# A change to a kernel

A Trainium2 kernel in raw Bass. Each change is traced through the code before it is run; then its result is given, and at the end why.

## The inputs

From the reference program:

~~~python
kernel_name = 'mk_flamingo_gated_d2_seqx_r8_0499d4'
~~~

The reference program's inputs, by name, type and shape:

~~~text
x: float32 [16, 64, 128]
ctx_1024: float32 [16, 64, 128]
g_xattn: float32 [2]
g_ffn: float32 [2]
L0_xattn_Wq: float32 [1024, 128]
L0_xattn_bq: float32 [1024]
L0_xattn_Wk: float32 [1024, 128]
L0_xattn_bk: float32 [1024]
L0_xattn_Wv: float32 [1024, 128]
L0_xattn_bv: float32 [1024]
L0_xattn_Wo: float32 [128, 1024]
L0_xattn_bo: float32 [128]
L0_ffn_w_gate: float32 [128, 8]
L0_ffn_w_g: float32 [8, 128, 176]
L0_ffn_w_u: float32 [8, 128, 176]
L0_ffn_w_d: float32 [8, 176, 128]
L1_xattn_Wq: float32 [128, 128]
L1_xattn_bq: float32 [128]
L1_xattn_Wk: float32 [128, 128]
L1_xattn_bk: float32 [128]
L1_xattn_Wv: float32 [128, 128]
L1_xattn_bv: float32 [128]
L1_ffn_w_q: float32 [1024, 128]
L1_ffn_w_k: float32 [256, 128]
L1_ffn_w_v: float32 [256, 128]
L1_ffn_w_o: float32 [128, 1024]
L1_ffn_g1: float32 [128]
L1_ffn_g2: float32 [128]
L1_ffn_w_gate: float32 [8, 128]
L1_ffn_w1: float32 [8, 448, 128]
L1_ffn_w3: float32 [8, 448, 128]
L1_ffn_w2: float32 [8, 128, 448]
~~~

## The kernel

This version passes the check below. Parts that the changes do not touch are left out, as marked.

~~~python
from contextlib import ExitStack
import numpy as np
import concourse.bass as bass
from concourse import mybir
F32 = mybir.dt.float32
F32R = mybir.dt.float32r
BF16 = mybir.dt.bfloat16
ALU = mybir.AluOpType
ACT = mybir.ActivationFunctionType
AX = mybir.AxisListType.X
P = 128
B, S, D = 16, 64, 128
TOK = B * S
NT = TOK // P
HALF = TOK // 2
E = 8
HP0 = 8
HP1 = 4
M0 = 11
PAIRS = 4
MT = 7
QMAX = 15.0
MAGIC = 1.5 * 2.0 ** 23
LN_EPS = 1e-5
C_ID, C_CAU, C_BLK, C_COS, C_SIN, C_COSK, C_SINK, C_REV, C_END = (
# ... lines 26 to 28 left out
WST = 3 * P + 2
def build(nc, cst_d, vec_d, x_d, ctx_d, w0_d, wo0_d, sel0_d, sel1_d, gu0_d, d0_d, wx_d, wl_d, wm_d, out_d):
    with ExitStack() as ctx:
        def sb(name, shape, dt=F32):
            return ctx.enter_context(nc.sbuf_tensor(name, shape, dt))
        def sem(name):
            return ctx.enter_context(nc.semaphore(name))
        ps = ctx.enter_context(nc.psum_tensor("ps", [P, 8, 512], F32))
# ... lines 37 to 41 left out
        tg = sb("tg", [P, 4])
        wg_h = sb("wg_h", [P, 2 * E], F32R)
        wg_l = sb("wg_l", [P, 2 * E], F32R)
        half = sb("half", [P, NT])
# ... lines 46 to 50 left out
        x_tok = sb("x_tok", [P, NT, D])
        nrm = sb("nrm", [P, NT, D])
        hs = sb("hs", [P, NT, D])
        xh = sb("xh", [P, TOK], F32R)
        xl = sb("xl", [P, TOK], F32R)
# ... lines 56 to 58 left out
        bst = sb("bst", [P, NT, 6])
        bmv = sb("bmv", [P, NT, 2])
        ve = sb("ve", [P, NT])
        rs = sb("rs", [P, NT])
        wst = sb("wst", [P, WST])
        w_h = sb("w_h", [P, 3 * P], F32R)
# ... lines 65 to 83 left out
        g_h = sb("g_h", [E, TOK], F32R)
        g_l = sb("g_l", [E, TOK], F32R)
        gu_st = sb("gu_st", [P, 2 * P])
        gu_h = sb("gu_h", [P, 2 * P], F32R)
        gu_l = sb("gu_l", [P, 2 * P], F32R)
        d_st = sb("d_st", [P, D])
        act = sb("act", [P, 2, 512])
        hid1 = sb("hid1", [P, 2, 512])
        hid = sb("hid", [P, 2, 512])
# ... lines 93 to 117 left out
        def bank(n):
            return ps[:, n, :]
        s = {n: sem(n) for n in (
            "cst_in", "vec_in", "x_in", "ctx_in", "wo0_in", "sel_in", "w0_in", "gu_in", "d_in", "wx_in", "wl_in",
            "wm_in", "scr_in", "stored",
            "pool_set", "tanh_done", "dve_set", "hi_set", "lo_set",
            "dve_step", "ve_ready", "rstd_ready", "nrm_ready", "turned", "xh_ready", "xl_ready",
# ... lines 125 to 136 left out
        def mm3(out, a_h, a_l, b_h, b_l, start=True, stop=True):
            nc.tensor.matmul(out, a_h, b_h, start=start, stop=False, skip_group_check=True)
            nc.tensor.matmul(out, a_h, b_l, start=False, stop=False, skip_group_check=True)
            return nc.tensor.matmul(out, a_l, b_h, start=False, stop=stop, skip_group_check=True)
        def mm2(out, a, b_h, b_l):
            nc.tensor.matmul(out, a, b_h, start=True, stop=False, skip_group_check=True)
            return nc.tensor.matmul(out, a, b_l, start=False, stop=True, skip_group_check=True)
        def per_group(t, n, w, sl=slice(None)):
            return t.unsqueeze(2).to_broadcast([P, n, w])
        def of_batches(t, b):
            return t.rearrange("p a (t b q) -> p a t b q", b=2, q=S)[:, :, :, b, :]
        block = ctx.enter_context(nc.Block())
        @block.sync
        def _(sp):
            sp.dma_start(x_tok[:], x_d).then_inc(s["x_in"], 16)
            sp.dma_start(cst[:], cst_d).then_inc(s["cst_in"], 16)
            sp.dma_start(cT[:], ctx_d).then_inc(s["ctx_in"], 16)
            sp.dma_start(vec[:], vec_d).then_inc(s["vec_in"], 16)
            sp.dma_start(wst[:], w0_d[0]).then_inc(s["w0_in"], 16)
            sp.wait_ge(s["a_w_l"], 1)
            sp.wait_ge(s["a_act"], 2)
            sp.wait_ge(s["a_dve"], 2)
            sp.dma_start(wst[:], w0_d[1]).then_inc(s["w0_in"], 16)
            sp.dma_start(wo0[:], wo0_d).then_inc(s["wo0_in"], 16)
            sp.dma_start(sel0[:], sel0_d).then_inc(s["sel_in"], 16)
            sp.dma_start(sel1[:], sel1_d).then_inc(s["sel_in"], 16)
            sp.dma_start(wx_st[:], wx_d).then_inc(s["wx_in"], 16)
            sp.dma_start(gu_st[:], gu0_d[0]).then_inc(s["gu_in"], 16)
            sp.dma_start(d_st[:], d0_d[0]).then_inc(s["d_in"], 16)
            sp.dma_start(st[:, 0:20, :], wl_d).then_inc(s["wl_in"], 16)
            with sp.Fori(0, HP0 - 1) as j:
                sp.wait_ge(s["a_w_l"], j + 2)
                sp.wait_ge(s["a_act"], 3 * j + 5)
                sp.wait_ge(s["a_dve"], 3 * j + 5)
                sp.dma_start(wst[:], w0_d[bass.ds(j + 2, 1)].rearrange("n p c -> (n p) c")).then_inc(s["w0_in"], 16)
            with sp.Fori(0, M0 - 1) as m:
                sp.wait_ge(s["f_w_l"], m + 1)
                sp.dma_start(gu_st[:], gu0_d[bass.ds(m + 1, 1)].rearrange("n p c -> (n p) c")).then_inc(s["gu_in"], 16)
                sp.wait_ge(s["f_down"], 2 * m + 2)
                sp.dma_start(d_st[:], d0_d[bass.ds(m + 1, 1)].rearrange("n p c -> (n p) c")).then_inc(s["d_in"], 16)
            sp.wait_ge(s["q_stats"], 1)
            sp.dma_start(wscR[0:64, :], wsc[64:128, :]).then_inc(s["scr_in"], 16)
            sp.dma_start(wscR[64:128, :], wsc[0:64, :]).then_inc(s["scr_in"], 16)
            for p in range(PAIRS):
                if p == 0:
                    sp.wait_ge(s["a_out"], O_L1 + 4 * HP1)
                else:
                    sp.wait_ge(s["m_turn"], 5 * p)
                sp.dma_start(st[:, 0:21, :], wm_d[p]).then_inc(s["wm_in"], 16)
            sp.wait_ge(s["x_new"], 5)
            sp.dma_start(out_d, x_tok[:]).then_inc(s["stored"], 16)
            sp.wait_ge(s["stored"], 16)
        @block.gpsimd
        def _(pool):
            nc.gpsimd.memset(qbd[:], 0.0)
            nc.gpsimd.memset(half[:], -0.5)
            nc.gpsimd.memset(magic[:], MAGIC).then_inc(s["pool_set"], 1)
            pool.wait_ge(s["pool_set"], 1)
            def rstd(k):
                pool.wait_ge(s["ve_ready"], k + 1)
                nc.gpsimd.tensor_tensor(rs[:], ve[:], half[:], ALU.pow).then_inc(s["rstd_ready"], 1)
            def normalise(n, c, nb, w):
                pool.wait_ge(s["a_den"], n + c + 1)
                pr = prob[:, c, :].rearrange("p (b k) -> p b k", k=w)
                nc.gpsimd.tensor_tensor(pr, pr, per_group(rden[:, nb * c:nb * (c + 1)], nb, w),
                                        ALU.mult).then_inc(s["a_norm"], 1)
# ... lines 203 to 259 left out
        def _(sc):
# ... lines 261 to 267 left out
            def turn_hi(k, scale=1.0):
                for c in range(2):
                    sc.wait_ge(s["turned"], 2 * k + c + 1)
                    nc.scalar.activation(xh[:, 512 * c:512 * c + 512], bank(4 + c), ACT.Copy,
                                         scale=scale).then_inc(s["xh_ready"], 1)
            def exps(n, scale):
                for c in range(2):
                    sc.wait_ge(s["a_sub"], n + c + 1)
                    nc.scalar.activation(prob[:, c, :], prob[:, c, :], ACT.Exp, scale=scale).then_inc(s["a_exp"], 1)
            def attT_copy(n):
                sc.wait_ge(s["a_attT"], 2 * n + 1)
                nc.scalar.activation(attT[:, 0:4, :], bank(4).rearrange("p (t q) -> p t q", q=P),
                                     ACT.Copy).then_inc(s["a_attT_act"], 1)
            def queries_in(n):
                sc.wait_ge(s["a_proj"], n)
                for h in range(2):
                    r = slice(64 * h, 64 * h + 64)
                    ins = nc.scalar.activation(qbd[r, 0:8, h, :], ps[r, 2, :].rearrange("p (b q) -> p b q", q=S),
                                               ACT.Identity, bias=wst[r, 3 * P:3 * P + 1])
                ins.then_inc(s["a_act"], 1)
            def keys_in(n):
                sc.wait_ge(s["a_proj"], n)
                nc.scalar.activation(kT[:, 0, 0:512], bank(2), ACT.Identity,
                                     bias=wst[:, 3 * P + 1:3 * P + 2]).then_inc(s["a_act"], 1)
            turn_hi(0)
            sc.wait_ge(s["pool_set"], 1)
            queries_in(1)
            keys_in(3)
            def pair_step(j, first, last):
                if not first:
                    attT_copy(j - 1)
                exps(2 * j, 0.125)
                if not first:
                    sc.wait_ge(s["a_out"], 2 * j - 1)
                    nc.scalar.activation(of_batches(big[:, bass.ds(j - 1, 1), :], 0), ps[:, 6:7, :].rearrange(
                        "p a (t q) -> p a t q", q=S), ACT.Copy).then_inc(s["a_out_act"], 1)
                sc.wait_ge(s["w0_in"], 16 * j + 32)
                sc.wait_ge(s["a_proj"], 6 * j + 4)
                nc.scalar.activation(w_h[:], wst[:, 0:3 * P], ACT.Copy).then_inc(s["a_w_h"], 1)
                sc.wait_ge(s["a_proj"], 6 * j + 5)
                nc.scalar.activation(v_sb[:, 0:4, :], bank(2).rearrange("p (t d) -> p t d", d=P),
                                     ACT.Copy).then_inc(s["a_act"], 1)
                if not last:
                    queries_in(6 * j + 7)
                    keys_in(6 * j + 9)
# ... lines 313 to 320 left out
            def y_first(k, n_ready, src, bias=None):
                sc.wait_ge(s["y_ready"], n_ready)
                if bias is None:
                    nc.scalar.activation(yT[:, 0:512], src, ACT.Copy).then_inc(s["yT_act"], 1)
                else:
                    nc.scalar.activation(yT[:, 0:512], src, ACT.Identity, bias=bias).then_inc(s["yT_act"], 1)
            sc.wait_ge(s["yc_ready"], 1)
            y_first(0, 1, bank(0), yc[:])
            sc.wait_ge(s["gu_in"], 16)
            nc.scalar.activation(gu_h[:], gu_st[:], ACT.Copy).then_inc(s["f_w_h"], 1)
            turn_hi(1)
            sc.wait_ge(s["g_sub"], 1)
            nc.scalar.activation(gp[:], gp[:], ACT.Exp).then_inc(s["g_exp"], 1)
            def gate_rows(k):
                for c in range(2):
                    sc.wait_ge(s["gT"], 2 * k + c + 1)
                    nc.scalar.activation(g_h[:, 512 * c:512 * c + 512], ps[0:E, 4 + c, :],
                                         ACT.Copy).then_inc(s["g_h_ready"], 1)
            def expert_step(m, first, last):
                for c in range(2):
                    sc.wait_ge(s["f_gu"], 2 * m + c + 1)
                    if not first:
                        sc.wait_ge(s["f_h1"], 2 * m + c - 1)
                    nc.scalar.activation(act[:, c, :], bank(c), ACT.Silu).then_inc(s["f_act"], 1)
                    if c == 0 and not last:
                        sc.wait_ge(s["gu_in"], 16 * m + 32)
                        sc.wait_ge(s["f_gu"], 2 * m + 2)
                        nc.scalar.activation(gu_h[:], gu_st[:], ACT.Copy).then_inc(s["f_w_h"], 1)
            gate_rows(0)
            expert_step(0, True, False)
            with sc.Fori(1, M0 - 1) as m:
                expert_step(m, False, False)
            expert_step(M0 - 1, False, True)
            sc.wait_ge(s["f_down"], 2 * M0 - 1)
            nc.scalar.activation(yT[:, 0:512], bank(6), ACT.Copy).then_inc(s["yT_act"], 1)
            sc.wait_ge(s["wx_in"], 16)
# ... lines 357 to 413 left out
            def m_prep(p):
                sc.wait_ge(s["m_stats"], p + 1)
                for g in range(21):
                    nc.scalar.activation(st[:, g, :], st[:, g, :], ACT.Identity, scale=qrs[:, g:g + 1],
                                         bias=magic[:]).then_inc(s["m_round"], 1)
# ... lines 419 to 447 left out
        def _(pe):
            T = nc.tensor
            def turn_norm(k):
                pe.wait_ge(s["nrm_ready"], k + 1)
                for c in range(2):
                    for t in range(4):
                        ins = T.transpose(ps[:, 4 + c, P * t:P * t + P], nrm[:, 4 * c + t, :], ident)
                    ins.then_inc(s["turned"], 1)
            def turn_back(k, src=None):
                src = yT if src is None else src
                for c in range(2):
                    if k < 4:
                        pe.wait_ge(s["yT_act" if c == 0 else "yT_dve"], k + 1)
                    for t in range(4):
                        o = 512 * c + P * t
                        ins = T.transpose(ps[:, 2 + c, P * t:P * t + P], src[:, o:o + P], ident)
                    ins.then_inc(s["back"], 1)
# ... lines 465 to 468 left out
            def project(i, out_bank, w0, src_h, src_l, c):
                return mm3(bank(out_bank), w_h[:, w0:w0 + P], w_l[:, w0:w0 + P],
                           src_h[:, 512 * c:512 * c + 512], src_l[:, 512 * c:512 * c + 512])
# ... lines 472 to 519 left out
            def pair_step(j, first, last):
                if not first:
                    turn_probs(j - 1)
                pe.wait_ge(s["a_act"], 3 * j + 2)
                pe.wait_ge(s["a_dve"], 3 * j + 2)
                scores(2 * j if not first else 0, lambda b: qbd[:, b, :, :], lambda b: kT[:, 0, S * b:S * b + S],
                       caub[:], 8, S)
                if not first:
                    values0(j - 1, first=False) if not PEEL_SECOND else None
                pe.wait_ge(s["a_w_l"], j + 2)
                for c in range(2):
                    pe.wait_ge(s["a_act" if c == 0 else "a_dve"], 3 * j + 2)
                    for t in range(4):
                        o = 512 * c + P * t
                        ins = mm3(ps[:, 2 + c, P * t:P * t + P], ch[:, o:o + P], cl[:, o:o + P],
                                  w_h[:, 2 * P:3 * P], w_l[:, 2 * P:3 * P])
                    ins.then_inc(s["a_proj"], 1)
                if not last:
                    q_and_k_next(j)
# ... lines 539 to 543 left out
            PEEL_SECOND = False
# ... lines 545 to 564 left out
            def gate_logits(k):
                pe.wait_ge(s["xl_ready"], 2 * (4 if k else 1) + 2)
                for t in range(NT):
                    ins = mm3(ps[:, 6, E * t:E * t + E], xh[:, P * t:P * t + P], xl[:, P * t:P * t + P],
                              wg_h[:, E * k:E * k + E], wg_l[:, E * k:E * k + E])
                ins.then_inc(s["logits"], 1)
            def gates_turned(k):
                pe.wait_ge(s["gates"], k + 1)
                for c in range(2):
                    for t in range(4):
                        ins = T.transpose(ps[0:E, 4 + c, P * t:P * t + P], lg[:, 4 * c + t, :], ident)
                    ins.then_inc(s["gT"], 1)
            def gate_up(m, first):
                pe.wait_ge(s["f_w_l"], m + 1)
                for c in range(2):
                    if not first:
                        pe.wait_ge(s["f_act"], 2 * m + c - 1)
                        pe.wait_ge(s["f_h1"], 2 * m + c - 1)
                    x0, x1 = xh[:, 512 * c:512 * c + 512], xl[:, 512 * c:512 * c + 512]
                    mm3(bank(c), gu_h[:, 0:P], gu_l[:, 0:P], x0, x1)
                    mm3(bank(2 + c), gu_h[:, P:2 * P], gu_l[:, P:2 * P], x0, x1).then_inc(s["f_gu"], 1)
            def expert_step(m, first, last):
                pe.wait_ge(s["f_sel"], m + 1)
                for c in range(2):
                    if not first:
                        pe.wait_ge(s["f_hid"], 2 * m + c - 1)
                    mm2(bank(4 + c), selr0[:], g_h[:, 512 * c:512 * c + 512],
                        g_l[:, 512 * c:512 * c + 512]).then_inc(s["f_gate"], 1)
                if not last:
                    gate_up(m + 1, False)
                pe.wait_ge(s["d_in"], 16 * m + 16)
                for c in range(2):
                    pe.wait_ge(s["f_hid"], 2 * m + c + 1)
                    T.matmul(bank(6 + c), d_st[:], hid[:, c, :], start=first, stop=last,
                             skip_group_check=True).then_inc(s["f_down"], 1)
            turn_norm(1)
            gate_logits(0)
            gate_up(0, True)
            gates_turned(0)
            pe.wait_ge(s["g_h_ready"], 2)
            pe.wait_ge(s["g_l_ready"], 2)
            expert_step(0, True, False)
            with pe.Fori(1, M0 - 1) as m:
                expert_step(m, False, False)
            expert_step(M0 - 1, False, True)
            turn_back(1)
            turn_norm(2)
            pe.wait_ge(s["xl_ready"], 6)
# ... lines 613 to 637 left out
                    pe.wait_ge(s["q_clip"], 4 * n + t + 1)
                    ins = T.transpose(ps[:, n, P * t:P * t + P], st[:, 4 * n + t, :], ident)
                ins.then_inc(s["w_turn"], 1)
            pe.wait_ge(s["x_new"], 3)
            for n, b in ((2, 2), (3, 6), (4, 7)):
                for t in range(4):
                    pe.wait_ge(s["q_deq"], 4 * (n - 2) + t + 1)
# ... lines 645 to 655 left out
            def rotate(hp):
                for hh in range(2):
                    for c in range(2):
                        n = 4 * hp + 2 * hh + c
                        x0, x1 = xh[:, 512 * c:512 * c + 512], xl[:, 512 * c:512 * c + 512]
                        if n >= 1:
                            pe.wait_ge(s["r_q1"], n)
                        mm2(bank(2), wqT[:, 2 * hp + hh, :], x0, x1).then_inc(s["r_ps"], 1)
                        if n >= 1:
                            pe.wait_ge(s["r_q2"], n)
                        mm2(bank(3), wqR[:, 2 * hp + hh, :], x0, x1).then_inc(s["r_ps"], 1)
# ... lines 667 to 791 left out
        def _(dve):
            V = nc.vector
            steps = [0]
            def step(ins):
                steps[0] += 1
                ins.then_inc(s["dve_step"], 1)
                dve.wait_ge(s["dve_step"], steps[0])
            dve.wait_ge(s["x_in"], 16)
            def norm(k, src, dst, rms, done=None):
                for t in range(NT):
                    ins = V.bn_stats(bst[:, t, :], src[:, t, :])
                step(ins)
                for t in range(NT):
                    ins = V.bn_aggr(bmv[:, t, :], bst[:, t, :])
                step(ins)
                if rms:
                    step(V.tensor_tensor(ve[:], bmv[:, :, 0], bmv[:, :, 0], ALU.mult))
                    V.scalar_tensor_tensor(ve[:], ve[:], LN_EPS, bmv[:, :, 1], ALU.add,
                                           ALU.add).then_inc(s["ve_ready"], 1)
                else:
                    V.tensor_scalar(ve[:], bmv[:, :, 1], LN_EPS, None, ALU.add).then_inc(s["ve_ready"], 1)
                dve.wait_ge(s["rstd_ready"], k + 1)
                for t in range(NT):
                    if rms:
                        ins = V.tensor_scalar(dst[:, t, :], src[:, t, :], rs[:, t:t + 1], None, ALU.mult)
                    else:
                        ins = V.tensor_scalar(dst[:, t, :], src[:, t, :], bmv[:, t, 0:1], rs[:, t:t + 1],
                                              ALU.subtract, ALU.mult)
                if done is None:
                    step(ins)
                else:
                    ins.then_inc(done, 1)
            def turn_lo(k, gain=None):
                for c in range(2):
                    dve.wait_ge(s["xh_ready"], 2 * k + c + 1)
                    o = slice(512 * c, 512 * c + 512)
                    V.scalar_tensor_tensor(xl[:, o], bank(4 + c), 1.0 if gain is None else gain,
                                           xh[:, o].bitcast(F32), ALU.mult, ALU.subtract).then_inc(s["xl_ready"], 1)
            norm(0, x_tok, nrm, False, s["nrm_ready"])
            dve.wait_ge(s["cst_in"], 16)
            V.tensor_copy(idb[:], ident)
            V.tensor_copy(caub[:], cst[:, C_CAU:C_CAU + S])
# ... lines 834 to 839 left out
            def w_lo(n):
                dve.wait_ge(s["a_w_h"], n)
                V.tensor_tensor(w_l[:], wst[:, 0:3 * P], w_h[:].bitcast(F32), ALU.subtract).then_inc(s["a_w_l"], 1)
            def queries_in(n):
                dve.wait_ge(s["a_proj"], n)
                for h in range(2):
                    r = slice(64 * h, 64 * h + 64)
                    ins = V.tensor_scalar(qbd[r, 8:16, h, :], ps[r, 3, :].rearrange("p (b q) -> p b q", q=S),
                                          wst[r, 3 * P:3 * P + 1], None, ALU.add)
                ins.then_inc(s["a_dve"], 1)
            def keys_in(n):
                dve.wait_ge(s["a_proj"], n)
                V.tensor_scalar(kT[:, 0, 512:1024], bank(3), wst[:, 3 * P + 1:3 * P + 2], None,
                                ALU.add).then_inc(s["a_dve"], 1)
# ... lines 854 to 858 left out
            def softmax_in(n, nb, w):
                for c in range(2):
                    dve.wait_ge(s["a_scores"], n + c + 1)
                    sc3 = bank(c).rearrange("p (b k) -> p b k", k=w)
                    m = mx[:, nb * c:nb * c + nb]
                    V.tensor_reduce(m, sc3, AX, ALU.max).then_inc(s["a_max"], 1)
                    dve.wait_ge(s["a_max"], n + c + 1)
                    V.tensor_tensor(prob[:, c, :].rearrange("p (b k) -> p b k", k=w), sc3, per_group(m, nb, w),
                                    ALU.subtract).then_inc(s["a_sub"], 1)
            def softmax_sum(n, c, nb, w):
                dve.wait_ge(s["a_exp"], n + c + 1)
                d = den[:, nb * c:nb * c + nb]
                V.tensor_reduce(d, prob[:, c, :].rearrange("p (b k) -> p b k", k=w), AX, ALU.add).then_inc(s["a_sum"], 1)
                dve.wait_ge(s["a_sum"], n + c + 1)
                V.reciprocal(rden[:, nb * c:nb * c + nb], d).then_inc(s["a_den"], 1)
            def attT_copy(n):
                dve.wait_ge(s["a_attT"], 2 * n + 2)
                V.tensor_copy(attT[:, 4:8, :], bank(5).rearrange("p (t q) -> p t q", q=P)).then_inc(s["a_attT_dve"], 1)
            def pair_step(j, first, last):
                if not first:
                    attT_copy(j - 1)
                softmax_in(2 * j, 8, S)
                if not first:
                    dve.wait_ge(s["a_out"], 2 * j)
                    V.tensor_copy(of_batches(big[:, bass.ds(j - 1, 1), :], 1), ps[:, 7:8, :].rearrange(
                        "p a (t q) -> p a t q", q=S)).then_inc(s["a_out_dve"], 1)
                w_lo(j + 2)
                softmax_sum(2 * j, 0, 8, S)
                dve.wait_ge(s["a_proj"], 6 * j + 6)
                V.tensor_copy(v_sb[:, 4:8, :], bank(3).rearrange("p (t d) -> p t d", d=P)).then_inc(s["a_dve"], 1)
                softmax_sum(2 * j, 1, 8, S)
                if not last:
                    queries_in(6 * j + 8)
                    keys_in(6 * j + 10)
# ... lines 893 to 903 left out
            dve.wait_ge(s["y_ready"], 2)
            V.tensor_scalar(yT[:, 512:1024], bank(1), yc[:], None, ALU.add).then_inc(s["yT_dve"], 1)
            def residual(k, gate):
                for c in range(2):
                    dve.wait_ge(s["back"], 2 * k + c + 1)
                    xx = x_tok[:, 4 * c:4 * c + 4, :]
                    ins = V.scalar_tensor_tensor(xx, bank(2 + c).rearrange("p (t d) -> p t d", d=D),
                                                 tg[:, gate:gate + 1], xx, ALU.mult, ALU.add)
                    if c == 0:
                        step(ins)
                ins.then_inc(s["x_new"], 1)
                dve.wait_ge(s["x_new"], k + 1)
            dve.wait_ge(s["tanh_done"], 1)
            residual(0, 0)
            norm(1, x_tok, nrm, False, s["nrm_ready"])
            dve.wait_ge(s["f_w_h"], 1)
            V.tensor_tensor(gu_l[:], gu_st[:], gu_h[:].bitcast(F32), ALU.subtract).then_inc(s["f_w_l"], 1)
            dve.wait_ge(s["sel_in"], 32)
            V.tensor_copy(selr1[:], sel1[:]).then_inc(s["selr"], 1)
            V.tensor_copy(selr0[:], sel0[:, 0:P]).then_inc(s["f_sel"], 1)
# ... lines 924 to 954 left out
                    V.tensor_tensor(g_l[:, o], ps[0:E, 4 + c, :], g_h[:, o].bitcast(F32),
                                    ALU.subtract).then_inc(s["g_l_ready"], 1)
            gating(0)
            def expert_step(m, first, last):
                for c in range(2):
                    dve.wait_ge(s["f_act"], 2 * m + c + 1)
                    if not first:
                        dve.wait_ge(s["f_hid"], 2 * m + c - 1)
                    V.tensor_tensor(hid1[:, c, :], act[:, c, :], bank(2 + c), ALU.mult).then_inc(s["f_h1"], 1)
                    if c == 0 and not last:
                        dve.wait_ge(s["f_w_h"], m + 2)
                        V.tensor_tensor(gu_l[:], gu_st[:], gu_h[:].bitcast(F32),
                                        ALU.subtract).then_inc(s["f_w_l"], 1)
                for c in range(2):
                    dve.wait_ge(s["f_h1"], 2 * m + c + 1)
                    dve.wait_ge(s["f_gate"], 2 * m + c + 1)
                    if not first:
                        dve.wait_ge(s["f_down"], 2 * m + c - 1)
                    V.tensor_tensor(hid[:, c, :], hid1[:, c, :], bank(4 + c), ALU.mult).then_inc(s["f_hid"], 1)
                if not last:
                    V.tensor_copy(selr0[:], sel0[:, bass.ds((m + 1) * P, P)]).then_inc(s["f_sel"], 1)
            expert_step(0, True, False)
            with dve.Fori(1, M0 - 1) as m:
                expert_step(m, False, False)
            expert_step(M0 - 1, False, True)
            dve.wait_ge(s["f_down"], 2 * M0)
            V.tensor_copy(yT[:, 512:1024], bank(7)).then_inc(s["yT_dve"], 1)
            residual(1, 2)
            norm(2, x_tok, nrm, False, s["nrm_ready"])
            dve.wait_ge(s["hi_set"], 3)
            V.tensor_tensor(wx_l[:], wx_st[:], wx_h[:].bitcast(F32), ALU.subtract).then_inc(s["lo_set"], 1)
            turn_lo(2)
# ... lines 987 to 1013 left out
            def clip(g, sem_out):
                V.tensor_scalar(st[:, g, :], st[:, g, :], qlo[:, g:g + 1], qhi[:, g:g + 1], ALU.max,
                                ALU.min).then_inc(sem_out, 1)
            dve.wait_ge(s["wl_in"], 16)
            quant_stats(20, lambda: V.tensor_copy(wsc[:], qsc[:, 0:8]), s["q_stats"])
            for g in range(20):
                dve.wait_ge(s["q_round"], g + 1)
                clip(g, s["q_clip"])
            residual(2, 1)
            dve.wait_ge(s["w_act"], 2)
            for a in range(2):
                ins = V.tensor_copy(wqR[:, :, 64 * a:64 * a + 64], wqT[:, :, 64 - 64 * a:128 - 64 * a].bitcast(F32))
# ... lines 1026 to 1028 left out
            dve.wait_ge(s["w_turn"], 5)
            V.tensor_copy(woT[:, 4:8, :], bank(7).rearrange("p (t d) -> p t d", d=P)).then_inc(s["w_dve"], 1)
            norm(3, x_tok, hs, False)
            norm(4, hs, nrm, True, s["nrm_ready"])
            turn_lo(3, vec[:, V_G1:V_G1 + 1])
            for t in range(1, NT, 2):
                dve.wait_ge(s["kv_ps"], t + 1)
# ... lines 1036 to 1046 left out
            def rotate(hp):
                for hh in range(2):
                    for c in range(2):
                        n = 4 * hp + 2 * hh + c
                        h = 2 * hp + hh
                        for i, (dst, scale, table, done) in enumerate(((q1s, wsc, cosT, "r_q1"),
                                                                       (q2s, wscR, sinT, "r_q2"))):
                            dve.wait_ge(s["r_ps"], 2 * n + i + 1)
                            if n >= 2:
                                dve.wait_ge(s["r_q"], n - 1)
                            V.scalar_tensor_tensor(dst[:, n % 2, :].rearrange("p (b q) -> p b q", q=S),
                                                   bank(2 + i).rearrange("p (b q) -> p b q", q=S),
                                                   scale[:, h:h + 1], table, ALU.mult, ALU.mult).then_inc(s[done], 1)
            dve.wait_ge(s["scr_in"], 32)
            dve.wait_ge(s["x_new"], 3)
            rotate(0)
            dve.wait_ge(s["q_deq"], 44)
            kk = st[:, 0:32, :].rearrange("p (t g) d -> p t g d", g=4)[:, :, 0:2, :]
# ... lines 1065 to 1102 left out
                if c == 0:
                    step(ins)
            ins.then_inc(s["x_new"], 1)
            dve.wait_ge(s["x_new"], 4)
            norm(5, hs, nrm, True, s["nrm_ready"])
            def m_prep(p):
                dve.wait_ge(s["wm_in"], 16 * p + 16)
                if p > 0:
                    dve.wait_ge(s["m_act"], 2 * MT * p)
                quant_stats(21, lambda: V.tensor_copy(msc[:], qsc[:, 0:2 * MT]), s["m_stats"])
                for g in range(21):
                    dve.wait_ge(s["m_round"], 21 * p + g + 1)
                    clip(g, s["m_clip"])
# ... lines 1116 to 1170 left out
def constants():
# ... lines 1172 to 1182 left out
    c[:, C_COSK:C_COSK + D], c[:, C_SINK:C_SINK + D] = np.tile(cos, (2, 1)), np.tile(sin, (2, 1))
# ... lines 1184 to 1187 left out
def kernel(**inputs):
# ... lines 1189 to 1193 left out
    row = lambda v: np.tile(v[None], (P, 1))
# ... lines 1195 to 1220 left out
    for k in arrays:
        arrays[k] = np.ascontiguousarray(arrays[k])
        args.append(nc.dram_tensor(k + "_dram", arrays[k].shape, F32, kind="ExternalInput").ap())
    args.append(nc.dram_tensor("out_dram", (P, NT, D), F32, kind="ExternalOutput").ap())
# ... lines 1225 to 1229 left out
~~~

## The check

Each version is built for the chip and then run in the instruction-level simulator with its race detector on. The run must end, and the outputs must be finite and agree with the reference within bounds. A version can fail by a data race, a semaphore race, a deadlock, NaN or inf, wrong values, a read of memory that it has not written, or a refusal by the build. The simulator fills memory that was never written with NaN and refuses most reads of bytes that still belong to an earlier tile. The race detector takes semaphore waits and drains, with what follows from them, as order. Queue order serves between TensorE's matmuls and transposes, except in the row-tile case below; on another engine it does not order a compute instruction's write after an earlier compute instruction's read, whatever the distance. It also counts as data races, when nothing orders them, two engines on one PSUM bank and 32-partition quadrant, reads included; two matmuls from different row tiles of one tiling mode into one bank and quadrant; and two Pool instructions in which different Q7 cores both read or both write the same 16 partitions, the cores being counted from each operand's start partition. A wait on an engine's compute instruction covers its earlier compute instructions. Most reads of SBUF or PSUM bytes last written under another tensor's name are refused, padding included.

## Change 1, to the kernel above

~~~diff
--- before.py
+++ after.py
@@ -84,9 +84,9 @@
         g_h = sb("g_h", [E, TOK], F32R)
         g_l = sb("g_l", [E, TOK], F32R)
         gu_st = sb("gu_st", [P, 2 * P])
-        gu_h = sb("gu_h", [P, 2 * P], F32R)
-        gu_l = sb("gu_l", [P, 2 * P], F32R)
-        d_st = sb("d_st", [P, D])
+        gu_h = sb("gu_h", [P, 2, 2 * P], F32R)
+        gu_l = sb("gu_l", [P, 2, 2 * P], F32R)
+        d_st = sb("d_st", [P, 2, D])
         act = sb("act", [P, 2, 512])
         hid1 = sb("hid1", [P, 2, 512])
         hid = sb("hid", [P, 2, 512])
@@ -118,7 +118,7 @@
         def bank(n):
             return ps[:, n, :]
         s = {n: sem(n) for n in (
-            "cst_in", "vec_in", "x_in", "ctx_in", "wo0_in", "sel_in", "w0_in", "gu_in", "d_in", "wx_in", "wl_in",
+            "cst_in", "vec_in", "x_in", "ctx_in", "wo0_in", "sel_in", "w0_in", "gu_in", "d_in0", "d_in1", "wx_in", "wl_in",
             "wm_in", "scr_in", "stored",
             "pool_set", "tanh_done", "dve_set", "hi_set", "lo_set",
             "dve_step", "ve_ready", "rstd_ready", "nrm_ready", "turned", "xh_ready", "xl_ready",
@@ -162,18 +162,28 @@
             sp.dma_start(sel1[:], sel1_d).then_inc(s["sel_in"], 16)
             sp.dma_start(wx_st[:], wx_d).then_inc(s["wx_in"], 16)
             sp.dma_start(gu_st[:], gu0_d[0]).then_inc(s["gu_in"], 16)
-            sp.dma_start(d_st[:], d0_d[0]).then_inc(s["d_in"], 16)
+            for m in range(2):
+                sp.dma_start(d_st[:, m, :], d0_d[m]).then_inc(s[f"d_in{m}"], 16)
             sp.dma_start(st[:, 0:20, :], wl_d).then_inc(s["wl_in"], 16)
             with sp.Fori(0, HP0 - 1) as j:
                 sp.wait_ge(s["a_w_l"], j + 2)
                 sp.wait_ge(s["a_act"], 3 * j + 5)
                 sp.wait_ge(s["a_dve"], 3 * j + 5)
                 sp.dma_start(wst[:], w0_d[bass.ds(j + 2, 1)].rearrange("n p c -> (n p) c")).then_inc(s["w0_in"], 16)
-            with sp.Fori(0, M0 - 1) as m:
-                sp.wait_ge(s["f_w_l"], m + 1)
-                sp.dma_start(gu_st[:], gu0_d[bass.ds(m + 1, 1)].rearrange("n p c -> (n p) c")).then_inc(s["gu_in"], 16)
-                sp.wait_ge(s["f_down"], 2 * m + 2)
-                sp.dma_start(d_st[:], d0_d[bass.ds(m + 1, 1)].rearrange("n p c -> (n p) c")).then_inc(s["d_in"], 16)
+            sp.wait_ge(s["f_w_l"], 1)
+            sp.dma_start(gu_st[:], gu0_d[1]).then_inc(s["gu_in"], 16)
+            with sp.Fori(0, M0 - 3, 2) as m:
+                for u in range(2):
+                    sp.wait_ge(s["f_w_l"], m + u + 2)
+                    sp.dma_start(gu_st[:], gu0_d[bass.ds(m + u + 2, 1)].rearrange("n p c -> (n p) c")).then_inc(
+                        s["gu_in"], 16)
+                    sp.wait_ge(s["f_down"], 2 * (m + u) + 2)
+                    sp.dma_start(d_st[:, u, :], d0_d[bass.ds(m + u + 2, 1)].rearrange("n p c -> (n p) c")).then_inc(
+                        s[f"d_in{u}"], 16)
+            sp.wait_ge(s["f_w_l"], M0 - 1)
+            sp.dma_start(gu_st[:], gu0_d[M0 - 1]).then_inc(s["gu_in"], 16)
+            sp.wait_ge(s["f_down"], 2 * (M0 - 2))
+            sp.dma_start(d_st[:, 0, :], d0_d[M0 - 1]).then_inc(s["d_in0"], 16)
             sp.wait_ge(s["q_stats"], 1)
             sp.dma_start(wscR[0:64, :], wsc[64:128, :]).then_inc(s["scr_in"], 16)
             sp.dma_start(wscR[64:128, :], wsc[0:64, :]).then_inc(s["scr_in"], 16)
@@ -183,7 +193,7 @@
                 else:
                     sp.wait_ge(s["m_turn"], 5 * p)
                 sp.dma_start(st[:, 0:21, :], wm_d[p]).then_inc(s["wm_in"], 16)
-            sp.wait_ge(s["x_new"], 5)
+            sp.wait_ge(s["x_new"], 3)
             sp.dma_start(out_d, x_tok[:]).then_inc(s["stored"], 16)
             sp.wait_ge(s["stored"], 16)
         @block.gpsimd
@@ -193,8 +203,10 @@
             nc.gpsimd.memset(magic[:], MAGIC).then_inc(s["pool_set"], 1)
             pool.wait_ge(s["pool_set"], 1)
             def rstd(k):
-                pool.wait_ge(s["ve_ready"], k + 1)
-                nc.gpsimd.tensor_tensor(rs[:], ve[:], half[:], ALU.pow).then_inc(s["rstd_ready"], 1)
+                for c in range(2):
+                    pool.wait_ge(s["ve_ready"], 2 * k + c + 1)
+                    h = slice(4 * c, 4 * c + 4)
+                    nc.gpsimd.tensor_tensor(rs[:, h], ve[:, h], half[:, h], ALU.pow).then_inc(s["rstd_ready"], 1)
             def normalise(n, c, nb, w):
                 pool.wait_ge(s["a_den"], n + c + 1)
                 pr = prob[:, c, :].rearrange("p (b k) -> p b k", k=w)
@@ -294,6 +306,9 @@
             queries_in(1)
             keys_in(3)
             def pair_step(j, first, last):
+                sc.wait_ge(s["w0_in"], 16 * j + 32)
+                sc.wait_ge(s["a_proj"], 6 * j + 4)
+                nc.scalar.activation(w_h[:], wst[:, 0:3 * P], ACT.Copy).then_inc(s["a_w_h"], 1)
                 if not first:
                     attT_copy(j - 1)
                 exps(2 * j, 0.125)
@@ -301,9 +316,6 @@
                     sc.wait_ge(s["a_out"], 2 * j - 1)
                     nc.scalar.activation(of_batches(big[:, bass.ds(j - 1, 1), :], 0), ps[:, 6:7, :].rearrange(
                         "p a (t q) -> p a t q", q=S), ACT.Copy).then_inc(s["a_out_act"], 1)
-                sc.wait_ge(s["w0_in"], 16 * j + 32)
-                sc.wait_ge(s["a_proj"], 6 * j + 4)
-                nc.scalar.activation(w_h[:], wst[:, 0:3 * P], ACT.Copy).then_inc(s["a_w_h"], 1)
                 sc.wait_ge(s["a_proj"], 6 * j + 5)
                 nc.scalar.activation(v_sb[:, 0:4, :], bank(2).rearrange("p (t d) -> p t d", d=P),
                                      ACT.Copy).then_inc(s["a_act"], 1)
@@ -327,7 +339,7 @@
             sc.wait_ge(s["yc_ready"], 1)
             y_first(0, 1, bank(0), yc[:])
             sc.wait_ge(s["gu_in"], 16)
-            nc.scalar.activation(gu_h[:], gu_st[:], ACT.Copy).then_inc(s["f_w_h"], 1)
+            nc.scalar.activation(gu_h[:, 0, :], gu_st[:], ACT.Copy).then_inc(s["f_w_h"], 1)
             turn_hi(1)
             sc.wait_ge(s["g_sub"], 1)
             nc.scalar.activation(gp[:], gp[:], ACT.Exp).then_inc(s["g_exp"], 1)
@@ -336,21 +348,24 @@
                     sc.wait_ge(s["gT"], 2 * k + c + 1)
                     nc.scalar.activation(g_h[:, 512 * c:512 * c + 512], ps[0:E, 4 + c, :],
                                          ACT.Copy).then_inc(s["g_h_ready"], 1)
-            def expert_step(m, first, last):
+            def expert_step(m, par, first, last):
+                if not last:
+                    sc.wait_ge(s["gu_in"], 16 * m + 32)
+                    if not first:
+                        sc.wait_ge(s["f_gu"], 2 * m)
+                    nc.scalar.activation(gu_h[:, 1 - par, :], gu_st[:], ACT.Copy).then_inc(s["f_w_h"], 1)
                 for c in range(2):
                     sc.wait_ge(s["f_gu"], 2 * m + c + 1)
                     if not first:
                         sc.wait_ge(s["f_h1"], 2 * m + c - 1)
                     nc.scalar.activation(act[:, c, :], bank(c), ACT.Silu).then_inc(s["f_act"], 1)
-                    if c == 0 and not last:
-                        sc.wait_ge(s["gu_in"], 16 * m + 32)
-                        sc.wait_ge(s["f_gu"], 2 * m + 2)
-                        nc.scalar.activation(gu_h[:], gu_st[:], ACT.Copy).then_inc(s["f_w_h"], 1)
+            expert_step(0, 0, True, False)
             gate_rows(0)
-            expert_step(0, True, False)
-            with sc.Fori(1, M0 - 1) as m:
-                expert_step(m, False, False)
-            expert_step(M0 - 1, False, True)
+            with sc.Fori(1, M0 - 2, 2) as m:
+                expert_step(m, 1, False, False)
+                expert_step(m + 1, 0, False, False)
+            expert_step(M0 - 2, 1, False, False)
+            expert_step(M0 - 1, 0, False, True)
             sc.wait_ge(s["f_down"], 2 * M0 - 1)
             nc.scalar.activation(yT[:, 0:512], bank(6), ACT.Copy).then_inc(s["yT_act"], 1)
             sc.wait_ge(s["wx_in"], 16)
@@ -448,8 +463,8 @@
         def _(pe):
             T = nc.tensor
             def turn_norm(k):
-                pe.wait_ge(s["nrm_ready"], k + 1)
-                for c in range(2):
+                for c in range(2):
+                    pe.wait_ge(s["nrm_ready"], 2 * (k if k < 3 else k + 1) + c + 1)
                     for t in range(4):
                         ins = T.transpose(ps[:, 4 + c, P * t:P * t + P], nrm[:, 4 * c + t, :], ident)
                     ins.then_inc(s["turned"], 1)
@@ -574,39 +589,41 @@
                     for t in range(4):
                         ins = T.transpose(ps[0:E, 4 + c, P * t:P * t + P], lg[:, 4 * c + t, :], ident)
                     ins.then_inc(s["gT"], 1)
-            def gate_up(m, first):
+            def gate_up(m, par, c, first):
                 pe.wait_ge(s["f_w_l"], m + 1)
-                for c in range(2):
-                    if not first:
-                        pe.wait_ge(s["f_act"], 2 * m + c - 1)
-                        pe.wait_ge(s["f_h1"], 2 * m + c - 1)
-                    x0, x1 = xh[:, 512 * c:512 * c + 512], xl[:, 512 * c:512 * c + 512]
-                    mm3(bank(c), gu_h[:, 0:P], gu_l[:, 0:P], x0, x1)
-                    mm3(bank(2 + c), gu_h[:, P:2 * P], gu_l[:, P:2 * P], x0, x1).then_inc(s["f_gu"], 1)
-            def expert_step(m, first, last):
+                if not first:
+                    pe.wait_ge(s["f_act"], 2 * m + c - 1)
+                    pe.wait_ge(s["f_h1"], 2 * m + c - 1)
+                x0, x1 = xh[:, 512 * c:512 * c + 512], xl[:, 512 * c:512 * c + 512]
+                mm3(bank(c), gu_h[:, par, 0:P], gu_l[:, par, 0:P], x0, x1)
+                mm3(bank(2 + c), gu_h[:, par, P:2 * P], gu_l[:, par, P:2 * P], x0, x1).then_inc(s["f_gu"], 1)
+            def expert_step(m, par, first, last):
                 pe.wait_ge(s["f_sel"], m + 1)
                 for c in range(2):
                     if not first:
                         pe.wait_ge(s["f_hid"], 2 * m + c - 1)
                     mm2(bank(4 + c), selr0[:], g_h[:, 512 * c:512 * c + 512],
                         g_l[:, 512 * c:512 * c + 512]).then_inc(s["f_gate"], 1)
-                if not last:
-                    gate_up(m + 1, False)
-                pe.wait_ge(s["d_in"], 16 * m + 16)
-                for c in range(2):
+                pe.wait_ge(s[f"d_in{par}"], 8 * m + 16 - 8 * par)
+                for c in range(2):
+                    if not last:
+                        gate_up(m + 1, 1 - par, c, False)
                     pe.wait_ge(s["f_hid"], 2 * m + c + 1)
-                    T.matmul(bank(6 + c), d_st[:], hid[:, c, :], start=first, stop=last,
+                    T.matmul(bank(6 + c), d_st[:, par, :], hid[:, c, :], start=first, stop=last,
                              skip_group_check=True).then_inc(s["f_down"], 1)
             turn_norm(1)
             gate_logits(0)
-            gate_up(0, True)
+            gate_up(0, 0, 0, True)
+            gate_up(0, 0, 1, True)
             gates_turned(0)
             pe.wait_ge(s["g_h_ready"], 2)
             pe.wait_ge(s["g_l_ready"], 2)
-            expert_step(0, True, False)
-            with pe.Fori(1, M0 - 1) as m:
-                expert_step(m, False, False)
-            expert_step(M0 - 1, False, True)
+            expert_step(0, 0, True, False)
+            with pe.Fori(1, M0 - 2, 2) as m:
+                expert_step(m, 1, False, False)
+                expert_step(m + 1, 0, False, False)
+            expert_step(M0 - 2, 1, False, False)
+            expert_step(M0 - 1, 0, False, True)
             turn_back(1)
             turn_norm(2)
             pe.wait_ge(s["xl_ready"], 6)
@@ -638,7 +655,7 @@
                     pe.wait_ge(s["q_clip"], 4 * n + t + 1)
                     ins = T.transpose(ps[:, n, P * t:P * t + P], st[:, 4 * n + t, :], ident)
                 ins.then_inc(s["w_turn"], 1)
-            pe.wait_ge(s["x_new"], 3)
+            pe.wait_ge(s["x_new"], 1)
             for n, b in ((2, 2), (3, 6), (4, 7)):
                 for t in range(4):
                     pe.wait_ge(s["q_deq"], 4 * (n - 2) + t + 1)
@@ -797,37 +814,39 @@
                 ins.then_inc(s["dve_step"], 1)
                 dve.wait_ge(s["dve_step"], steps[0])
             dve.wait_ge(s["x_in"], 16)
-            def norm(k, src, dst, rms, done=None):
-                for t in range(NT):
-                    ins = V.bn_stats(bst[:, t, :], src[:, t, :])
-                step(ins)
-                for t in range(NT):
-                    ins = V.bn_aggr(bmv[:, t, :], bst[:, t, :])
-                step(ins)
-                if rms:
-                    step(V.tensor_tensor(ve[:], bmv[:, :, 0], bmv[:, :, 0], ALU.mult))
-                    V.scalar_tensor_tensor(ve[:], ve[:], LN_EPS, bmv[:, :, 1], ALU.add,
-                                           ALU.add).then_inc(s["ve_ready"], 1)
-                else:
-                    V.tensor_scalar(ve[:], bmv[:, :, 1], LN_EPS, None, ALU.add).then_inc(s["ve_ready"], 1)
-                dve.wait_ge(s["rstd_ready"], k + 1)
-                for t in range(NT):
+            def norm(k, src, dst, rms, pre=None):
+                for c in range(2):
+                    if pre is not None:
+                        step(pre(c))
+                    h = slice(4 * c, 4 * c + 4)
+                    for t in range(4 * c, 4 * c + 4):
+                        ins = V.bn_stats(bst[:, t, :], src[:, t, :])
+                    step(ins)
+                    for t in range(4 * c, 4 * c + 4):
+                        ins = V.bn_aggr(bmv[:, t, :], bst[:, t, :])
+                    step(ins)
                     if rms:
-                        ins = V.tensor_scalar(dst[:, t, :], src[:, t, :], rs[:, t:t + 1], None, ALU.mult)
+                        step(V.tensor_tensor(ve[:, h], bmv[:, h, 0], bmv[:, h, 0], ALU.mult))
+                        V.scalar_tensor_tensor(ve[:, h], ve[:, h], LN_EPS, bmv[:, h, 1], ALU.add,
+                                               ALU.add).then_inc(s["ve_ready"], 1)
                     else:
-                        ins = V.tensor_scalar(dst[:, t, :], src[:, t, :], bmv[:, t, 0:1], rs[:, t:t + 1],
-                                              ALU.subtract, ALU.mult)
-                if done is None:
-                    step(ins)
-                else:
-                    ins.then_inc(done, 1)
+                        V.tensor_scalar(ve[:, h], bmv[:, h, 1], LN_EPS, None, ALU.add).then_inc(s["ve_ready"], 1)
+                for c in range(2):
+                    dve.wait_ge(s["rstd_ready"], 2 * k + c + 1)
+                    for t in range(4 * c, 4 * c + 4):
+                        if rms:
+                            ins = V.tensor_scalar(dst[:, t, :], src[:, t, :], rs[:, t:t + 1], None, ALU.mult)
+                        else:
+                            ins = V.tensor_scalar(dst[:, t, :], src[:, t, :], bmv[:, t, 0:1], rs[:, t:t + 1],
+                                                  ALU.subtract, ALU.mult)
+                    ins.then_inc(s["nrm_ready"], 1)
             def turn_lo(k, gain=None):
                 for c in range(2):
                     dve.wait_ge(s["xh_ready"], 2 * k + c + 1)
                     o = slice(512 * c, 512 * c + 512)
                     V.scalar_tensor_tensor(xl[:, o], bank(4 + c), 1.0 if gain is None else gain,
                                            xh[:, o].bitcast(F32), ALU.mult, ALU.subtract).then_inc(s["xl_ready"], 1)
-            norm(0, x_tok, nrm, False, s["nrm_ready"])
+            norm(0, x_tok, nrm, False)
             dve.wait_ge(s["cst_in"], 16)
             V.tensor_copy(idb[:], ident)
             V.tensor_copy(caub[:], cst[:, C_CAU:C_CAU + S])
@@ -875,18 +894,18 @@
                 dve.wait_ge(s["a_attT"], 2 * n + 2)
                 V.tensor_copy(attT[:, 4:8, :], bank(5).rearrange("p (t q) -> p t q", q=P)).then_inc(s["a_attT_dve"], 1)
             def pair_step(j, first, last):
+                w_lo(j + 2)
                 if not first:
                     attT_copy(j - 1)
                 softmax_in(2 * j, 8, S)
+                softmax_sum(2 * j, 0, 8, S)
+                softmax_sum(2 * j, 1, 8, S)
                 if not first:
                     dve.wait_ge(s["a_out"], 2 * j)
                     V.tensor_copy(of_batches(big[:, bass.ds(j - 1, 1), :], 1), ps[:, 7:8, :].rearrange(
                         "p a (t q) -> p a t q", q=S)).then_inc(s["a_out_dve"], 1)
-                w_lo(j + 2)
-                softmax_sum(2 * j, 0, 8, S)
                 dve.wait_ge(s["a_proj"], 6 * j + 6)
                 V.tensor_copy(v_sb[:, 4:8, :], bank(3).rearrange("p (t d) -> p t d", d=P)).then_inc(s["a_dve"], 1)
-                softmax_sum(2 * j, 1, 8, S)
                 if not last:
                     queries_in(6 * j + 8)
                     keys_in(6 * j + 10)
@@ -904,20 +923,16 @@
             dve.wait_ge(s["y_ready"], 2)
             V.tensor_scalar(yT[:, 512:1024], bank(1), yc[:], None, ALU.add).then_inc(s["yT_dve"], 1)
             def residual(k, gate):
-                for c in range(2):
+                def half_of(c):
                     dve.wait_ge(s["back"], 2 * k + c + 1)
                     xx = x_tok[:, 4 * c:4 * c + 4, :]
-                    ins = V.scalar_tensor_tensor(xx, bank(2 + c).rearrange("p (t d) -> p t d", d=D),
-                                                 tg[:, gate:gate + 1], xx, ALU.mult, ALU.add)
-                    if c == 0:
-                        step(ins)
-                ins.then_inc(s["x_new"], 1)
-                dve.wait_ge(s["x_new"], k + 1)
+                    return V.scalar_tensor_tensor(xx, bank(2 + c).rearrange("p (t d) -> p t d", d=D),
+                                                  tg[:, gate:gate + 1], xx, ALU.mult, ALU.add)
+                return half_of
             dve.wait_ge(s["tanh_done"], 1)
-            residual(0, 0)
-            norm(1, x_tok, nrm, False, s["nrm_ready"])
+            norm(1, x_tok, nrm, False, residual(0, 0))
             dve.wait_ge(s["f_w_h"], 1)
-            V.tensor_tensor(gu_l[:], gu_st[:], gu_h[:].bitcast(F32), ALU.subtract).then_inc(s["f_w_l"], 1)
+            V.tensor_tensor(gu_l[:, 0, :], gu_st[:], gu_h[:, 0, :].bitcast(F32), ALU.subtract).then_inc(s["f_w_l"], 1)
             dve.wait_ge(s["sel_in"], 32)
             V.tensor_copy(selr1[:], sel1[:]).then_inc(s["selr"], 1)
             V.tensor_copy(selr0[:], sel0[:, 0:P]).then_inc(s["f_sel"], 1)
@@ -955,17 +970,16 @@
                     V.tensor_tensor(g_l[:, o], ps[0:E, 4 + c, :], g_h[:, o].bitcast(F32),
                                     ALU.subtract).then_inc(s["g_l_ready"], 1)
             gating(0)
-            def expert_step(m, first, last):
-                for c in range(2):
+            def expert_step(m, par, first, last):
+                for c in range(2):
+                    if c == 1 and not last:
+                        dve.wait_ge(s["f_w_h"], m + 2)
+                        V.tensor_tensor(gu_l[:, 1 - par, :], gu_st[:], gu_h[:, 1 - par, :].bitcast(F32),
+                                        ALU.subtract).then_inc(s["f_w_l"], 1)
                     dve.wait_ge(s["f_act"], 2 * m + c + 1)
                     if not first:
                         dve.wait_ge(s["f_hid"], 2 * m + c - 1)
                     V.tensor_tensor(hid1[:, c, :], act[:, c, :], bank(2 + c), ALU.mult).then_inc(s["f_h1"], 1)
-                    if c == 0 and not last:
-                        dve.wait_ge(s["f_w_h"], m + 2)
-                        V.tensor_tensor(gu_l[:], gu_st[:], gu_h[:].bitcast(F32),
-                                        ALU.subtract).then_inc(s["f_w_l"], 1)
-                for c in range(2):
                     dve.wait_ge(s["f_h1"], 2 * m + c + 1)
                     dve.wait_ge(s["f_gate"], 2 * m + c + 1)
                     if not first:
@@ -973,14 +987,15 @@
                     V.tensor_tensor(hid[:, c, :], hid1[:, c, :], bank(4 + c), ALU.mult).then_inc(s["f_hid"], 1)
                 if not last:
                     V.tensor_copy(selr0[:], sel0[:, bass.ds((m + 1) * P, P)]).then_inc(s["f_sel"], 1)
-            expert_step(0, True, False)
-            with dve.Fori(1, M0 - 1) as m:
-                expert_step(m, False, False)
-            expert_step(M0 - 1, False, True)
+            expert_step(0, 0, True, False)
+            with dve.Fori(1, M0 - 2, 2) as m:
+                expert_step(m, 1, False, False)
+                expert_step(m + 1, 0, False, False)
+            expert_step(M0 - 2, 1, False, False)
+            expert_step(M0 - 1, 0, False, True)
             dve.wait_ge(s["f_down"], 2 * M0)
             V.tensor_copy(yT[:, 512:1024], bank(7)).then_inc(s["yT_dve"], 1)
-            residual(1, 2)
-            norm(2, x_tok, nrm, False, s["nrm_ready"])
+            norm(2, x_tok, nrm, False, residual(1, 2))
             dve.wait_ge(s["hi_set"], 3)
             V.tensor_tensor(wx_l[:], wx_st[:], wx_h[:].bitcast(F32), ALU.subtract).then_inc(s["lo_set"], 1)
             turn_lo(2)
@@ -1019,7 +1034,10 @@
             for g in range(20):
                 dve.wait_ge(s["q_round"], g + 1)
                 clip(g, s["q_clip"])
-            residual(2, 1)
+            pre = residual(2, 1)
+            step(pre(0))
+            pre(1).then_inc(s["x_new"], 1)
+            dve.wait_ge(s["x_new"], 1)
             dve.wait_ge(s["w_act"], 2)
             for a in range(2):
                 ins = V.tensor_copy(wqR[:, :, 64 * a:64 * a + 64], wqT[:, :, 64 - 64 * a:128 - 64 * a].bitcast(F32))
@@ -1029,7 +1047,8 @@
             dve.wait_ge(s["w_turn"], 5)
             V.tensor_copy(woT[:, 4:8, :], bank(7).rearrange("p (t d) -> p t d", d=P)).then_inc(s["w_dve"], 1)
             norm(3, x_tok, hs, False)
-            norm(4, hs, nrm, True, s["nrm_ready"])
+            dve.wait_ge(s["nrm_ready"], 8)
+            norm(4, hs, nrm, True)
             turn_lo(3, vec[:, V_G1:V_G1 + 1])
             for t in range(1, NT, 2):
                 dve.wait_ge(s["kv_ps"], t + 1)
@@ -1058,7 +1077,7 @@
                                                    bank(2 + i).rearrange("p (b q) -> p b q", q=S),
                                                    scale[:, h:h + 1], table, ALU.mult, ALU.mult).then_inc(s[done], 1)
             dve.wait_ge(s["scr_in"], 32)
-            dve.wait_ge(s["x_new"], 3)
+            dve.wait_ge(s["x_new"], 1)
             rotate(0)
             dve.wait_ge(s["q_deq"], 44)
             kk = st[:, 0:32, :].rearrange("p (t g) d -> p t g d", g=4)[:, :, 0:2, :]
@@ -1103,8 +1122,8 @@
                 if c == 0:
                     step(ins)
             ins.then_inc(s["x_new"], 1)
-            dve.wait_ge(s["x_new"], 4)
-            norm(5, hs, nrm, True, s["nrm_ready"])
+            dve.wait_ge(s["x_new"], 2)
+            norm(5, hs, nrm, True)
             def m_prep(p):
                 dve.wait_ge(s["wm_in"], 16 * p + 16)
                 if p > 0:
~~~

### Trace

1. The hunks in order:
   - `gu_h`, `gu_l` and `d_st` gain a two-slot axis. `d_in` becomes `d_in0` and `d_in1`.
   - SP: first `d_st` loads, the `gu_st`/`d_st` stream by pairs, final `x_new` wait 5 to 3.
   - Pool: `rstd` by halves, two increments each.
   - ACT: the `w_h` copy moves to the head of `pair_step`. The expert weight copy moves ahead of the Silus, `expert_step(0)` goes before `gate_rows(0)`, and loops run by two.
   - PE: `turn_norm` waits per half, `gate_up` takes one `c`, `gate_up` and down are interleaved, and an `x_new` wait goes 3 to 1.
   - DVE: `norm` by halves with `pre`, `w_lo` and the softmax sums move earlier, `residual` returns a closure, `expert_step` is merged into one `c` loop, `x_new` numbers change, and there is a new `nrm_ready` wait of 8.

2. Slots and loops with M0 = 11. `Fori(1, M0 - 2, 2)` gives m = 1, 3, 5, 7, so experts 1 to 8. Experts 9 (par 1) and 10 (par 0) follow, and expert 0 precedes. Parity agrees with m everywhere. SP's `Fori(0, M0 - 3, 2)` gives m = 0, 2, 4, 6, so it loads weights 2 to 9. Weights 0, 1 and 10 are loaded outside. Each index is loaded once.

3. Does `d_in{par}` reach `8 * m + 16 - 8 * par` at the right load? Even m: 0 gives 16, 2 gives 32, 10 gives 96, which is six loads (0, 2, 4, 6, 8, 10). Odd m: 1 gives 16, 9 gives 80, which is five loads. For reuse, expert 2 into slot 0 waits `f_down` 2, so both halves of expert 0 are done. Expert 9 into slot 1 (m = 6, u = 1) waits 16, the end of expert 7. Expert 10 waits 18, the end of expert 8. Each semaphore has one load in flight, since that down needed the earlier load. Exact.

4. Can `gu_st` be overwritten while read? Load 1 waits `f_w_l` 1; load k waits `f_w_l` k, DVE's subtraction of weight k-1. That subtraction waited for `f_w_h` k, the ACT copy. Both readers are finished. ACT's `gu_in` wait `16 * m + 32` is load m+1.

5. Can ACT overwrite `gu_h[:, 1 - par, :]` while PE uses it? Step m writes weight m+1 over weight m-1. It waits `f_gu` 2m, which is gate_up(m-1) complete at c = 1. At m = 1 that is 2, gate_up(0); at m = 9 it is 18, gate_up(8). At m = 0 slot 1 is fresh. DVE's `gu_l` write waits `f_w_h` m+2 and inherits this order. DVE's earlier read of the slot preceded gate_up(m-1) through `f_w_l`. For the read side, gate_up(m+1) waits `f_w_l` m+2. No unwritten half is read.

6. Does the interleaving form a cycle? PE step n, c = 0: gate matmuls, then gate_up(n+1, c0) waiting `f_w_l` n+2, `f_act` 2n+1 and `f_h1` 2n+1.
   - DVE produces `f_w_l` n+2 in step n after hid(n,0).
   - hid(n,0) needs `f_gate` 2n+1, already issued before gate_up, and `f_down` 2n-1, from PE's previous step.
   - ACT's `f_w_h` n+2 needs load n+1 and `f_gu` 2n.
   - SP reaches load n+1 after `f_down` 2n-2, expert n-2, and `f_w_l` n+1, both past.
   
   At c = 1, gate_up needs h1(n,1), which needs `f_act` 2n+2 from gate_up(n,1), then hid(n,1) needs `f_down` 2n. All are earlier. The last step has neither gate_up nor weight copy, and hid(10,1) closes with `f_down` 20. No cycle.

7. Are the expert banks safe? gate_up(n+1,c) rewrites banks c and 2+c, and waits for Silu(n,c) and h1(n,c), their readers. Banks 4+c wait `f_hid` 2n+c-1. Banks 6 and 7 accumulate with `start` only on expert 0, and ACT reads bank 6 at `f_down` 21, expert 10's c0, the last write there. `selr0` is recopied after `f_gate` 2n+2. Clear.

8. ACT now runs `expert_step(0)` before `gate_rows(0)`. Does that block? It needs `gu_in` 32, after `f_w_l` 1 from DVE before `gating(0)`, and `f_gu` 1 and 2, which PE issues before `gates_turned(0)`. `g_exp` is already issued. The remaining body of `gating` is partly left out; printed waits show no need for ACT's gate rows before those points. DVE's `g_l` follows `g_h`, so banks 4 and 5 have one reader at a time.

9. Attention: is `w_h` overwritten too early? At step j ACT waits `a_proj` 6j+4, the K projection of pair j. The V projection that gives 6j+5 and 6j+6 itself waits `a_w_l` j+2, so it uses the new weights; the old ones were last used at 6j+4. j = 0: 4, load 1 (`w0_in` 32). j = 7: 46, `w0_in` 144, nine loads. SP's load j+1 waits `a_w_l` j+1 and `a_act`/`a_dve` 3j+2, all issued in step j-1. `w_lo(j + 2)` on DVE inherits the order through `a_w_h`. `q_and_k_next` is left out; its waits on `queries_in` are met by the end of step j-1 on both engines.

10. Softmax sums earlier: `a_exp` 2j+2 comes from ACT before its `a_out` wait, so DVE is not held by its own later copy. `v_sb` writes still wait `a_proj` 6j+5 and 6j+6, after `values0` on PE's queue. Reuse of `den` and `rden` follows `attT_copy`'s wait on the turned probabilities; `turn_probs` is left out and its place in the order is unchanged. Bank 7 is merely read later; PE's wait for `a_out_dve` lies in left-out `values0`.

11. Norm halves. `rstd` waits 2k+1 and 2k+2; DVE waits the same in `rstd_ready`. Pool reads `ve[:, 0:4]` while DVE writes `ve[:, 4:8]`: disjoint bytes. Both Pool halves start at partition 0, so cores keep their partitions. `bst` to `bmv` to `ve` are ordered by `step` and `ve_ready`. The next write of `bmv` after the unstepped scale reads: norm 3 to 4 has `nrm_ready` 8, and others have completion waits between. `hs` read in norm 4 is covered by the same wait.

12. `nrm_ready` counts: norms 0 to 5 end at 2, 4, 6, 8, 10, 12. `turn_norm` waits for k = 0, 1, 2: 1–2, 3–4, 5–6; k = 3: 9–10 (norm 4); k = 4: 11–12 (norm 5). Right. Both residual halves precede the first `nrm_ready`, so banks 2 and 3 are read before PE goes on.

13. `x_new`: residuals 0 and 1 no longer increment; `step(pre(c))` orders `x_tok` before `bn_stats`. Residual 2 makes 1, the next 2, the store's wait 3, each two below the old number. PE's wait of 1 still means residual 2 completed.

14. Growth is 2.5 KiB per partition, and the total cannot be formed. The new operands are SBUF slices starting at partition 0. The Trainium skill warns that a semaphore shared by two DMAs in flight can be satisfied early by a mix of their increments; the split `d_in0` and `d_in1` keeps the increments of the two opening loads apart.

15. Nothing printed fails. The riskiest access is ACT's early write of `gu_h[:, 1 - par, :]`, closed by `sc.wait_ge(s["f_gu"], 2 * m)`. The forecast is a pass, with residual doubt in left-out waits and space.

Verdict before the run: it passes the check (chance of passing: 85 in 100).

### Result

The version passed the check.

## Why change 1 passed

A near version failed with a semaphore race:

~~~text
SemaphoreRace: SP (I-134) increments semaphore 108:d_in from 48 to 64 and is not ordered after PE (I-1688)'s wait for it >= 48, which can be met by SP (I-114) (incremented it to 48) and also by this update: on hardware the wait may pass after either.
~~~

From that version to this one:

~~~diff
--- before.py
+++ after.py
@@ -119,5 +119,5 @@
             return ps[:, n, :]
         s = {n: sem(n) for n in (
-            "cst_in", "vec_in", "x_in", "ctx_in", "wo0_in", "sel_in", "w0_in", "gu_in", "d_in", "wx_in", "wl_in",
+            "cst_in", "vec_in", "x_in", "ctx_in", "wo0_in", "sel_in", "w0_in", "gu_in", "d_in0", "d_in1", "wx_in", "wl_in",
             "wm_in", "scr_in", "stored",
             "pool_set", "tanh_done", "dve_set", "hi_set", "lo_set",
@@ -164,5 +164,5 @@
             sp.dma_start(gu_st[:], gu0_d[0]).then_inc(s["gu_in"], 16)
             for m in range(2):
-                sp.dma_start(d_st[:, m, :], d0_d[m]).then_inc(s["d_in"], 16)
+                sp.dma_start(d_st[:, m, :], d0_d[m]).then_inc(s[f"d_in{m}"], 16)
             sp.dma_start(st[:, 0:20, :], wl_d).then_inc(s["wl_in"], 16)
             with sp.Fori(0, HP0 - 1) as j:
@@ -180,9 +180,9 @@
                     sp.wait_ge(s["f_down"], 2 * (m + u) + 2)
                     sp.dma_start(d_st[:, u, :], d0_d[bass.ds(m + u + 2, 1)].rearrange("n p c -> (n p) c")).then_inc(
-                        s["d_in"], 16)
+                        s[f"d_in{u}"], 16)
             sp.wait_ge(s["f_w_l"], M0 - 1)
             sp.dma_start(gu_st[:], gu0_d[M0 - 1]).then_inc(s["gu_in"], 16)
             sp.wait_ge(s["f_down"], 2 * (M0 - 2))
-            sp.dma_start(d_st[:, 0, :], d0_d[M0 - 1]).then_inc(s["d_in"], 16)
+            sp.dma_start(d_st[:, 0, :], d0_d[M0 - 1]).then_inc(s["d_in0"], 16)
             sp.wait_ge(s["q_stats"], 1)
             sp.dma_start(wscR[0:64, :], wsc[64:128, :]).then_inc(s["scr_in"], 16)
@@ -605,5 +605,5 @@
                     mm2(bank(4 + c), selr0[:], g_h[:, 512 * c:512 * c + 512],
                         g_l[:, 512 * c:512 * c + 512]).then_inc(s["f_gate"], 1)
-                pe.wait_ge(s["d_in"], 16 * m + 16)
+                pe.wait_ge(s[f"d_in{par}"], 8 * m + 16 - 8 * par)
                 for c in range(2):
                     if not last:
~~~

The place most easily broken is the completion count of the double-buffered `d_st`, because two of its loads can be in flight at once.

The near version counted both slots on `d_in`. Load 2 raises it to 48, and expert 2 waits for 48. Load 3 needs only `f_down` 4, the end of expert 1. So it can run before PE has passed that wait, and its increments can help meet it. The message says this: the update "from 48 to 64 and is not ordered after" PE's wait for `>= 48`. The opening loads 0 and 1 likewise run together.

In this version the increments go to `s[f"d_in{u}"]` and the wait is `pe.wait_ge(s[f"d_in{par}"], 8 * m + 16 - 8 * par)`. Expert 2 waits for 32 on `d_in0`. The next increment there is load 4, issued after `f_down` 6, which expert 2's second down matmul produces after its wait. Load 10 follows `f_down` 18, the end of expert 8. The final waits, 96 and 80, match six and five loads.

The deciding rule is behind the message: an increment that a `>=` wait did not count, but that could help meet it, must be ordered after that wait or after the increments that it counted. The Trainium skill's DMA page gives the hardware ground, that engines finish independently, and asks for one semaphore per in-flight slot. A chip run of either version is not run.

The trace in hindsight. The forecast was right. Step 3 decided it: "Each semaphore has one load in flight, since that down needed the earlier load", with counts that recompute. Step 14 ties the split only to the opening loads; step 3 carries the reason for the looped ones. Step 6 omits the `d_in` wait now ahead of `gate_up`; load n needs `f_down` 2n-2, already past, so no cycle arises. Steps 8, 9 and 10 rest partly on left-out `gating`, `q_and_k_next`, `turn_probs` and `values0`. The pass settles those doubts and the space total of step 14 for this check only.

To carry over. When a DMA buffer gains a second slot, check for each wait whether the next increment of the same semaphore can be issued both before that wait has passed and before the increments that it counts have landed; here one semaphore per slot, with each reload behind that slot's consumer, kept the count exact.
